# A change to a kernel

A Trainium2 kernel in raw Bass. Each change is traced through the code before it is run; then its result is given, and at the end why.

## The inputs

From the reference program:

~~~python
kernel_name = 'mk_metaformer_d2_conv_nhwc256_r4_e049c7'
~~~

The reference program's inputs, by name, type and shape:

~~~text
x: float32 [2, 32, 32, 64]
L0_conv_W_prep: float32 [64, 1280]
L0_conv_b_prep: float32 [1280]
L0_conv_intrinsic: float32 [8, 15, 15, 65]
L0_conv_W_fin: float32 [256, 64]
L0_conv_b_fin: float32 [64]
L0_ffn_gate_w: float32 [64, 8]
L0_ffn_gate_b: float32 [8]
L0_ffn_W1: float32 [8, 64, 128]
L0_ffn_b1: float32 [8, 128]
L0_ffn_W2: float32 [8, 128, 64]
L0_ffn_b2: float32 [8, 64]
L1_conv_weights: float32 [32, 32, 32, 32, 2]
L1_conv_pct: float32 [32, 33, 32]
L1_conv_w: float32 [32]
L1_ffn_router_w: float32 [8, 64]
L1_ffn_w1: float32 [8, 682, 64]
L1_ffn_w2: float32 [8, 64, 682]
L1_ffn_w3: float32 [8, 682, 64]
~~~

## The kernel

This version passes the check below. Parts that the changes do not touch are left out, as marked.

~~~python
from contextlib import ExitStack
import concourse.bass as bass
from concourse import mybir
ALU = mybir.AluOpType
ACT = mybir.ActivationFunctionType
F32 = mybir.dt.float32
F16 = mybir.dt.float16
I32 = mybir.dt.int32
AX_X = mybir.AxisListType.X
P = 128
B, HIMG, WIMG, C = 2, 32, 32, 64
NTOK = B * HIMG * WIMG
NT = NTOK // P
NG = 4
HD, WIN = 32, 8
PW = WIN * WIN
NW = NTOK // PW
REL = 2 * WIN - 1
BANK = 512
# ... lines 20 to 23 left out
def build(nc, inp, out):
    ctx = ExitStack()
    with ctx:
        def sb(name, shape, dt=F32):
            return ctx.enter_context(nc.sbuf_tensor(name, shape, dt))
        def sem(name):
            return ctx.enter_context(nc.semaphore(name))
        ARENA = sb("arena", [P, 199 * 256], F32)
        def at(off, cols, dt=F32):
# ... lines 33 to 37 left out
        XH = at(4 * K, NTOK, F16)
        XL = at(8 * K, NTOK, F16)
# ... lines 40 to 43 left out
        MF, NF = at(36 * K, NTOK), at(88 * K, NTOK)
        QF = [at(o * K, NTOK) for o in (44, 155)]
        KF = [at(o * K, NTOK) for o in (52, 36)]
        CC = at(60 * K, 4096).rearrange("p (c h b o) -> p c h b o", c=4, h=2, b=8)
        ET = at(76 * K, 1800).rearrange("p (t g y r) -> p t g y r", t=2, g=2, y=2)
        A2 = [at((96 + 4 * n) * K, 1024).rearrange("p (h k) -> p h k", h=2) for n in range(2)]
        C2 = at(115 * K, 4096).rearrange("p (h y i o) -> p h y i o", h=2, y=2, i=16)
        AB = at(131 * K, 4096).rearrange("p (h o b) -> p h o b", h=2, o=PW)
        V = [at(o * K, 2048).rearrange("p (b h d) -> p b h d", h=2, d=HD) for o in (147, 12)]
# ... lines 53 to 71 left out
        XT = at(4 * K, NTOK)
# ... lines 73 to 77 left out
        SX = at(108 * K, 8192).rearrange("p (m q n) -> p m q n", q=8, n=32)
        SXF = at(108 * K, 8192)
        stage = [at((112 + 3 * n) * K, 768) for n in range(4)]
        PRI = [at((140 + 8 * n) * K, 2048).rearrange("p (m b t) -> p m b t", b=2, t=32) for n in range(2)]
        pctr = at(76 * K, 1024).rearrange("p (m t) -> p m t", t=32)
        pctf = at(168 * K, 1024)[0:64, :].rearrange("p (m l) -> p m l", l=32)
        PCTW = at(156 * K, 2048).rearrange("p (m b l) -> p m b l", b=2, l=32)
        XF = at(164 * K, 2048).rearrange("p (m r i) -> p m r i", r=2, i=32)
# ... lines 86 to 105 left out
        before = RT[:, 144:208].rearrange("p (e f) -> p e f", e=8)
# ... lines 107 to 119 left out
        OR = at(128 * K, 32 * P, F16).rearrange("p (r c) -> p r c", r=P)
# ... lines 121 to 135 left out
        lg, eq, sc, l2, oh1, oh2, ex, cw = [at(24 * K + 512 * n, 128).rearrange("p (j e) -> p j e", e=8)
                                            for n in range(8)]
        ident = sb("ident", [P, P], F16)
        identF = sb("identF", [P, P])
        mask = sb("mask", [P, 16])
        bprep = sb("bprep", [P, 8])
        bfin = sb("bfin", [P, C])
        b2rep, B2R = sb("b2rep", [P, C]), sb("b2r", [P, 2 * C], F16)
        lane8, lane16, jmask = sb("lane8", [P, 8]), sb("lane16", [P, 16]), sb("jmask", [P, 4])
        small = sb("small", [P, 64])
        g0b, b1c, idxw = [small[:, 8 * n:8 * n + 8] for n in (2, 3, 4)]
# ... lines 147 to 155 stand in the diff
        var = sb("var", [P, NT])
        dev = sb("dev", [P, NT])
        PS = ctx.enter_context(nc.psum_tensor("ps", [P, 8 * BANK], F32))
        def bank(n, m=1):
            return PS[:, n * BANK:(n + m) * BANK]
        ld_x, ld_wp, ld_tbl, ld_small, st_out = sem("ld_x"), sem("ld_wp"), sem("ld_tbl"), sem("ld_small"), sem("st_out")
        vec, scratch_rdy = sem("vec_step"), sem("scratch_ready")
        ln_xc, ln_sq, ln_xn, ln_hi, ln_lo, ln_tp, xs_hi, xs_lo = [sem(s) for s in (
            "ln_centred", "ln_squared", "ln_normed", "ln_hi", "ln_lo", "ln_transposed", "xs_hi", "xs_lo")]
        wp_hi, wp_rdy, wf_hi, wf_rdy = [sem(s) for s in ("wprep_hi", "wprep_ready", "wfin_hi", "wfin_ready")]
        xw_hi, xw_lo, idf_rdy, cen_set, var_set, tbl_zero = [sem(s) for s in (
            "xw_hi", "xw_lo", "identf_ready", "cen_set", "var_set", "table_zeroed")]
        slot_rdy, out_act, out_dve = [sem(s) for s in ("slot_ready", "evicted_act", "evicted_dve")]
        c_out, ld_cc, ac_rdy = sem("c_written"), [sem(f"ld_cc{n}") for n in range(4)], sem("ac_ready")
        cen_rdy, st_rdy, s_kept, squared, var_rdy, val_rdy, o_read, o_hi, o_lo = [sem(s) for s in (
            "terms_centred", "scores_ready", "scores_kept", "scores_squared", "var_ready", "values_ready",
            "o_read", "o_hi", "o_lo")]
        k_summed, k_centred = sem("keys_summed"), sem("keys_centred")
        bfin_added, proj_rdy, x_rdy = sem("bfin_added"), sem("proj_ready"), sem("x_ready")
# ... lines 175 to 188 stand in the diff
        a_rdy, xf_rdy, b_rdy, sx_act, sx_dve, c_rdy, z_act, z_dve, d_rdy, yt_in, t_rdy, yt_rdy, e_rdy = [sem(n) for n in (
            "a_ready", "xf_ready", "b_ready", "sx_act", "sx_dve", "c_ready", "z_act", "z_dve", "d_ready", "y_whole",
            "t_ready", "yt_ready", "e_ready")]
        ys_hi = sem("ys_hi")
        w2_hi, w2_rdy, s_rdy = sem("w2_hi"), sem("w2_ready"), sem("silu_ready")
        hh_rdy, gg_rdy, gg_hi, gg_lo, yy_used, ys_rdy = [sem(n) for n in (
            "hh_ready", "gg_ready", "gg_hi", "gg_lo", "yy_used", "ys_ready")]
        ld_rt, st_init, st_rows, gathered = sem("ld_routing"), sem("st_init"), sem("st_rows"), [sem(f"gathered{n}") for n in range(4)]
        added = [sem("added_even"), sem("added_odd")]
        dst_rdy, kcol_set, ld_back, sum_rdy = sem("dst_ready"), sem("kcol_set"), [sem(f"ld_back{n}") for n in range(4)], sem("sum_ready")
        first_in = sem("first_in")
# ... lines 200 to 207 stand in the diff
            src = PS[32 * quad:32 * quad + 32, 0:1024].rearrange("p (m b q l) -> p m b q l", m=16, b=2, l=4)[:, :, :, :, g]
            dst = SX[32 * g:32 * g + 32, 16 * mh:16 * mh + 16, :, 4 * g + r:4 * g + 4:2]
# ... lines 210 to 215 stand in the diff
            src = bank(2 * g + s).bitcast(F16)[:, 0:BANK].rearrange("p (j b v) -> p j v b", j=4, v=8)
            dst = (XAh, XAl)[s]
            u0, half = 4 * (g % 2), g // 2
            return copy(bass.AP(dst.tensor, dst.offset + u0 * 256 + half * 16, [list(dst.ap[0]), [256, 4], [32, 8], [1, 16]]), src)
        def columns_win(copy, g, s):
            src = bank(2 * g + s).bitcast(F16)[:, 0:BANK].rearrange("p (j b v) -> p j b v", j=4, v=8)
# ... lines 222 to 236 stand in the diff
            return OT[hg].rearrange("p (j q) -> p j q", q=P)[:, (c // 2) * 8:(c // 2) * 8 + 8,
                                                            (c % 2) * 64:(c % 2) * 64 + 64]
        ORDER = [(x[0], int(x[1])) for x in (
            "m0 m1 m2 m3 v0 v1 c0 v2 c1 v3 c2 n0 c3 n1 a0 n2 a1 n3 q0 t0 k0 a2 t1 q1 a3 t2 k1 q2 t3 k2 q3 k3").split()]
        TYPE = {"n": 0, "q": 1, "k": 2, "m": 3}
# ... lines 242 to 255 left out
        parts = nc.dram_tensor("parts", (2 * (P + NTOK), C), F32).ap()
        block = ctx.enter_context(nc.Block())
        @block.sync
        def _(sp):
# ... lines 260 to 269 left out
            for y in range(2):
                for g in range(2):
                    src = bass.AP(bv.tensor, bv.offset + 128 * g + 32 * y, [[0, 64], [96 - 64 * y, 2], [1, 32]])
                    sp.dma_start(vbias[64 * y:64 * y + 64, g, :], src).then_inc(ld_small, 16)
            tables = inp["tables"].rearrange("p (n r) -> p n r", r=REL * REL)
            for q in range(4):
                rows = ET[32 * q:32 * q + 32, :, :, q % 2, :].rearrange("p t g r -> p (t g) r")
                sp.dma_start(rows, tables[32 * q:32 * q + 32]).then_inc(ld_tbl, 16)
            def c_round_trip(hg):
                for half in range(2):
                    sp.wait_ge(*outs(hg, ("c", 3, half)))
                for hp in range(2):
                    for g in range(4):
                        for y in range(2):
                            i0 = 64 * y + 16 * g
# ... lines 285 to 302 left out
            sp.wait_ge(x_rdy, 2)
            sp.dma_start(pctf.rearrange("p m l -> p (m l)"), inp["pctt"]).then_inc(ld_pc, 16)
            sp.dma_start(W2p.rearrange("p e c -> p (e c)"), inp["w2g"]).then_inc(ld_f0, 16)
            for n in range(16):
                if n >= 4:
                    sp.wait_ge(st_done, n - 3)
                sp.dma_start(stage[n % 4], inp["w13"][:, 768 * n:768 * (n + 1)]).then_inc(ld_st[n % 4], 16)
                if n == 3:
                    sp.dma_start(pctr.rearrange("p m t -> p (m t)"), inp["pctr"]).then_inc(ld_pc, 16)
                    sp.dma_start(GI.rearrange("p r n -> p (r n)"), inp["gi"]).then_inc(ld_gi, 16)
                if 4 <= n < 12:
                    load_weights(n - 4)
            sp.wait_ge(c_rdy, 4)
            sp.dma_start(w2f, inp["w2"]).then_inc(ld_w2, 16)
            sp.dma_start(RT, inp["routing"]).then_inc(ld_rt, 16)
            sp.dma_start(RT16, inp["routing16"]).then_inc(ld_rt, 16)
# ... lines 319 to 325 stand in the diff
                sp.wait_ge(added[n], 16 * ((NBLK + 1 - n) // 2))
            for q in range(4):
                for k in range(2):
                    rows = parts[k * (P + NTOK) + P:(k + 1) * (P + NTOK), :].rearrange("(p j) c -> p j c", p=P)
                    sp.dma_start(back[k][:, 4 * q:4 * q + 4, :], rows[:, 4 * q:4 * q + 4, :]).then_inc(ld_back[q], 16)
            for q in range(4):
                sp.wait_ge(sum_rdy, q + 1)
                sp.dma_start(out[P:, :].rearrange("(p j) c -> p j c", p=P)[:, 4 * q:4 * q + 4, :],
                             X[:, 4 * q:4 * q + 4, :]).then_inc(st_out, 16)
            sp.wait_ge(st_out, 64)
# ... lines 336 to 362 stand in the diff
                pe.wait_ge(xs_lo, NG)
                def project(o, kind, hg, k):
                    XX = (XAh, XAl) if kind in "nm" else (XH, XL)
                    col = TYPE[kind] * 256 + hg * P
                    for i, xs in enumerate(XX):
                        mm = pe.matmul(o, WP[:, col:col + P], xs[:, k * BANK:(k + 1) * BANK], start=(i == 0), stop=(i == 1))
# ... lines 369 to 379 left out
                def position_terms(kind, o, hg, t):
                    for n in range(4):
                        for g in range(4):
                            for hp in range(2):
                                rows = slice(64 * hp, 64 * hp + 64)
                                pos = 16 * t + 4 * n + g if kind == "a" else 16 * g + 4 * t + n
                                pi, pj = divmod(pos, 8)
                                src = (NF if kind == "a" else MF)[rows, pos * NW:(pos + 1) * NW]
# ... lines 388 to 391 left out
                                if kind == "a":
                                    dst = out_[:, n * P:(n + 1) * P]
                                else:
                                    dst = out_.rearrange("p (y i o) -> p y i o", y=2, i=4)[:, :, n, :]
# ... lines 396 to 457 left out
                def scores(cg):
# ... lines 459 to 464 left out
                    for b8 in range(8):
                        b = c * 8 + b8
                        for hp in range(2):
                            for y in range(2):
                                rows, yo = slice(64 * hp + 32 * y, 64 * hp + 32 * y + 32), y ^ hp
# ... lines 470 to 484 left out
                def values(cg):
# ... lines 486 to 494 left out
                    for b8 in range(8):
                        for hp in range(2):
                            for y in range(2):
                                yo = y ^ hp
                                rows = slice(64 * yo, 64 * yo + 64)
# ... lines 500 to 515 left out
                for j in range(NT):
# ... lines 517 to 520 left out
                    for hg in range(2):
                        ts = slice(j * P, (j + 1) * P)
                        for a, w in ((OTh, wfh), (OTl, wfh), (OTh, wfl)):
                            mm = pe.matmul(o, a[hg][:, ts], w[:, hg, :], start=(n == 0), stop=(n == 5))
                            n += 1
# ... lines 526 to 539 stand in the diff
                        pe.wait_ge(g_rdy, 2 * t)
                    for r in range(2):
                        rows = slice(64 * r, 64 * r + 64)
                        pe.matmul(bank(r), W1p[rows, e, :], XW(XT, f)[rows], start=True, stop=True).then_inc(h_rdy, 1)
                def gate_rows(t):
                    f, e = divmod(t, 8)
                    pe.wait_ge(spread_rdy, f + 1)
                    if t >= 1:
                        pe.wait_ge(gm_rdy, 2 * t)
                    for r in range(2):
                        rows = slice(64 * r, 64 * r + 64)
                        pe.matmul(bank(2 + r), sel[rows, e, :], spread[rows, f, :, :].rearrange("p j t -> p (j t)"),
                                  start=True, stop=True).then_inc(gb_rdy, 1)
                def outputs(t):
                    f, e = divmod(t, 8)
                    o = bank(4 + f)
                    pe.wait_ge(gm_rdy, 2 * t + 2)
                    if e == 0:
                        for s in range(2):
                            for r in range(2):
                                rows = slice(64 * r, 64 * r + 64)
# ... lines 561 to 574 left out
                pe.wait_ge(lg_read, 2)
# ... lines 576 to 580 left out
                pe.wait_ge(f0_rdy, 1)
                for t in range(16):
# ... lines 583 to 586 left out
                        outputs(t - 1)
                    if t == 9:
# ... lines 589 to 610 stand in the diff
                for m16 in range(16):
                    for mh in range(2):
                        m = 16 * mh + m16
                        mm = pe.matmul(PS[64 * mh:64 * mh + 64, m16 * 64:(m16 + 1) * 64],
                                       XF[:, m, :, :].rearrange("p r i -> p (r i)")[0:64],
# ... lines 616 to 619 left out
                for mb in range(4):
                    for m8 in range(8):
# ... lines 622 to 624 left out
                        for q in range(2):
                            for g in range(4):
                                lq = 2 * g + q
                                base = (m * 8 + lq) * 32 - 16 * q
                                mm = pe.matmul(bank(2 + mb)[32 * g:32 * g + 32, m8 * 64:(m8 + 1) * 64],
# ... lines 630 to 636 stand in the diff
                    for m8 in range(8):
                        m = 8 * mb + m8
                        o = bank((6, 7, 0, 1)[mb])[0:64, m8 * 64:(m8 + 1) * 64]
                        for n, c0 in ((0, 32), (1, 0)):
                            mm = pe.matmul(o, PRI[n][:, m, :, :].rearrange("p b t -> p (b t)"), Z3[:, m, c0:c0 + 64],
# ... lines 642 to 651 left out
                for n in range(2):
                    pe.wait_ge(yt_rdy, 2)
                    for og4 in (2 * n, 2 * n + 1):
                        for r in range(2):
                            for b in range(2):
                                for oh in range(2):
                                    q = 64 * b + 32 * oh
                                    mm = pe.matmul(bank(4 + n)[q:q + 32, (og4 % 2) * 256:(og4 % 2) * 256 + 256],
                                                   YT[:, 4 * oh + og4, r, 32 * b:32 * b + 32], GI[:, r, :],
# ... lines 661 to 669 stand in the diff
                for j in range(NT):
                    n = NT - j
                    mm = pe.matmul(bank(6)[:, 8 * (j + 1):8 * (NT + 1)].rearrange("p (j e) -> p j e", e=8), ones,
                                   picked[:, 8 * j:8 * j + 8].unsqueeze(1).broadcast_to([P, n, 8]), start=False,
                                   stop=(j == NT - 1))
# ... lines 675 to 682 left out
                pe.wait_ge(st_done, 16)
                expert, word = {}, [0]
                def transposes(b):
# ... lines 686 to 688 left out
                    dst = bank(4 + b % 2).bitcast(F16)
# ... lines 690 to 719 left out
                for b in range(NBLK + 2):
# ... lines 721 to 725 left out
                        outputs(b - 2, 1)
                    if b < NBLK:
# ... lines 728 to 746 stand in the diff
                for g in range(NG):
# ... lines 748 to 773 stand in the diff
            act.wait_ge(ld_small, LD_SMALL)
            norm(0, 8)
            act.copy(wfh[:], wff).then_inc(wf_hi, 1)
            def unit(hg, slot):
# ... lines 778 to 783 left out
                if kind in "nmqk":
                    dst = {"n": NF, "m": MF, "q": QF[hg], "k": KF[hg]}[kind]
                    ins = act.activation(XW(dst, k), o, ACT.Identity, bias=bcol(kind, hg))
                elif kind == "a":
                    ins = act.copy(A2[k % 2][:, half, :], o)
                else:
                    if hg and k == 0:
                        act.wait_ge(c_out, C_OUT)
                    ins = act.copy(C2[:, half, :, 4 * k:4 * k + 4, :].rearrange("p y i o -> p y (i o)"),
# ... lines 793 to 797 left out
            def std(cg):
# ... lines 799 to 801 left out
                act.activation(rsc[cg % 2], bank(7), ACT.Sqrt, bias=mask[:, 7:8]).then_inc(std_rdy, 1)
            def output_hi(cg):
                act.wait_ge(o_read, cg + 1)
                act.copy(ots(OTh, cg // 4, cg % 4), O32[cg % 2].rearrange("p (j t) -> p j t", t=64)).then_inc(o_hi, 1)
            for cg in range(8):
# ... lines 807 to 814 left out
                if cg >= 3:
                    act.wait_ge(val_rdy, cg - 2)
# ... lines 817 to 823 stand in the diff
            def expert_stage(n):
                act.wait_ge(ld_st[n % 4], 16 * (n // 4 + 1))
                act.copy(W13[:, n % 8, n // 8, :], stage[n % 4]).then_inc(st_hi, 1)
# ... lines 827 to 831 left out
            def ffn0_main():
                for t in range(16):
                    for it in (2 * t, 2 * t + 1):
                        e = t % 8
                        act.wait_ge(h_rdy, it + 1)
                        if it >= 6:
# ... lines 838 to 854 stand in the diff
                    ins = act.copy(*mixing(n))
                ins.then_inc(sx_act, 1)
                for mb in range(4):
                    act.wait_ge(c_rdy, mb + 1)
                    act.copy(Z3[:, 8 * mb:8 * mb + 8, 32:96],
                             bank(2 + mb).rearrange("p (m n) -> p m n", n=64)).then_inc(z_act, 1)
                act.wait_ge(xf_rdy, 4)
                for mb in (0, 2):
                    act.wait_ge(d_rdy, mb + 1)
                    act.copy(modes(mb), bank((6, 7, 0, 1)[mb])[0:64, :].rearrange("p (m n) -> p m n", n=64)).then_inc(yt_in, 1)
                act.wait_ge(t_rdy, 1)
                act.copy(YT[:, 0:4, :, :].rearrange("p g r n -> p (g r n)"), bank(2)).then_inc(yt_rdy, 1)
            def ffn1():
# ... lines 868 to 873 stand in the diff
                    if not (isinstance(b, int) and b < 2):
                        act.wait_ge(yy_used, 2 * b + half - 3)
                    act.copy(fh[2 * odd + half], f32[half]).then_inc(gg_hi, 1)
# ... lines 877 to 911 left out
        def _(pool):
# ... lines 913 to 936 left out
            for cg in range(8):
                if cg < 4:
                    add_terms(1, cg)
                if cg == 5:
# ... lines 941 to 957 stand in the diff
            pool.wait_ge(st_rows, 32)
# ... lines 959 to 975 left out
        def _(dve):
# ... lines 977 to 981 left out
            def rows(a, g):
# ... lines 983 to 985 left out
            def centre(L, groups):
                for g in groups:
                    link(dve.tensor_reduce(mu[:, 4 * g:4 * g + 4], rows(X, g), AX_X, ALU.add))
                    dve.scalar_tensor_tensor(rows(xc, g), wide(mu, g), -1.0 / C, rows(X, g), ALU.mult, ALU.add).then_inc(ln_xc, 1)
            def norm(L, centred_before=0):
                centre(L, range(centred_before, NG))
                for g in range(NG):
                    dve.wait_ge(ln_sq, NG * L + g + 1)
                    dve.tensor_reduce(var[:, 4 * g:4 * g + 4], rows(sq, g), AX_X, ALU.add).then_inc(ln_var, 1)
                for g in range(NG):
                    dve.wait_ge(ln_dev, NG * L + g + 1)
# ... lines 997 to 1015 stand in the diff
            for g in range(NG):
                dve.wait_ge(ln_tp, g + 1)
                columns_oi(dve.tensor_copy, g, 1).then_inc(xs_lo, 1)
            for g in range(NG):
                columns_win(dve.tensor_copy, g, 1).then_inc(xw_lo, 1)
            dve.tensor_copy(identF[:], ident[:]).then_inc(idf_rdy, 1)
# ... lines 1022 to 1033 left out
            def attention():
# ... lines 1035 to 1042 left out
                for hg in range(2):
                    for s, slot in enumerate(SLOTS):
# ... lines 1045 to 1049 left out
                        if kind == "t":
# ... lines 1051 to 1053 left out
                            ins = dve.tensor_tensor(AB[:, half, 16 * k:16 * k + 16, :], o.rearrange("p (o b) -> p o b", b=NW),
                                                    bb, ALU.add)
                        elif kind == "v":
                            bb = vbias[:, hg, :].unsqueeze(1).broadcast_to([P, 8, 64])
                            ins = dve.tensor_tensor(V[hg][:, 8 * k:8 * k + 8, :, :].rearrange("p b h d -> p b (h d)"),
                                                    o.rearrange("p (b n) -> p b n", b=8), bb, ALU.add)
                        elif kind == "c":
                            if hg and k == 0:
                                dve.wait_ge(c_out, C_OUT)
                            ins = dve.tensor_copy(C2[:, half, :, 4 * k:4 * k + 4, :].rearrange("p y i o -> p y (i o)"),
                                                  o.rearrange("p (y n) -> p y n", y=2))
                        else:
                            ins = dve.tensor_scalar(XW({"n": NF, "m": MF}[kind], k), o, bcol(kind, hg), None, ALU.add)
# ... lines 1067 to 1071 left out
                for cg in range(8):
# ... lines 1073 to 1081 left out
                    ins = dve.tensor_tensor(O32[cg % 2].rearrange("p (i w j) -> p w i j", i=8, w=8),
                                            bank(6 - cg % 2).rearrange(v, w=8, i=8), rsc[cg % 2].rearrange(v, w=8, i=8), ALU.mult)
                    ins.then_inc(o_read, 1)
                dve.wait_ge(bfin_added, 1)
                for n in range(2):
# ... lines 1087 to 1090 left out
                        ffn0_constants()
                    dve.wait_ge(x_rdy, n + 1)
# ... lines 1093 to 1108 stand in the diff
                iw = idxw.unsqueeze(1).broadcast_to([P, NT, 8])
                def first_largest(a, m, oh):
                    link(dve.tensor_tensor(eq, a, wide8(m[:]), ALU.is_equal))
                    link(dve.tensor_tensor(sc, eq, iw, ALU.mult))
                    link(dve.tensor_reduce(sm[:], sc, AX_X, ALU.max))
                    link(dve.tensor_tensor(oh, sc, wide8(sm[:]), ALU.is_equal))
                first_largest(lg, m1, oh1)
                yield
                f = "p j e -> p (j e)"
                link(dve.scalar_tensor_tensor(l2.rearrange(f), oh1.rearrange(f), -3e38, lg.rearrange(f), ALU.mult, ALU.add))
                link(dve.tensor_reduce(m2[:], l2, AX_X, ALU.max))
                yield
                first_largest(l2, m2, oh2)
                link(dve.tensor_tensor(eq, oh1, oh2, ALU.add))
                if n:
                    dve.tensor_copy(picked[:, 0:8 * NT], eq.rearrange("p j e -> p (j e)")).then_inc(pick_rdy, 1)
                yield
                dve.wait_ge(ex_rdy, n + 1)
                link(dve.tensor_reduce(sm[:], ex, AX_X, ALU.add))
                link(dve.reciprocal(sm[:], sm[:]))
                link(dve.tensor_tensor(ex, ex, wide8(sm[:]), ALU.mult))
                link(dve.tensor_tensor(cw, ex, eq, ALU.mult))
                if n:
                    link(dve.tensor_reduce(sm[:], cw, AX_X, ALU.add))
                    link(dve.tensor_scalar(sm[:], sm[:], 1e-9, None, ALU.add))
# ... lines 1134 to 1147 stand in the diff
                    gates = cw.rearrange("p (f j r) e -> p f r j e", f=2, r=2)[:, :, r, :, :]
                    dve.tensor_copy(cws[:, :, r, 0, :, :], gates).then_inc(cw_hi, 1)
# ... lines 1150 to 1153 left out
                for n in range(2):
                    row = bank(6).bitcast(F16)[:, n * P:(n + 1) * P].unsqueeze(1).broadcast_to([P, 4, P])
                    dve.tensor_tensor(spread[:, n, :, :], row, jmask[:].unsqueeze(2).broadcast_to([P, 4, P]),
                                      ALU.mult).then_inc(spread_rdy, 1)
                def gated(it):
                    dve.wait_ge(g_rdy, it + 1)
                    dve.wait_ge(gb_rdy, it + 1)
                    if it >= 4:
                        dve.wait_ge(y_used, it // 2 - 1)
                    dve.tensor_tensor(gp[it % 4], g32[it % 6], bank(2 + it % 2), ALU.mult).then_inc(gm_rdy, 1)
# ... lines 1164 to 1181 left out
                        add(0)
                keep(1)
# ... lines 1184 to 1194 stand in the diff
                    ins = dve.tensor_copy(*mixing(n))
                ins.then_inc(sx_dve, 1)
                for mb in range(4):
                    dve.wait_ge(z_act, mb + 1)
                    dve.tensor_scalar(Z3[:, 8 * mb:8 * mb + 8, 0:32], Z3[:, 8 * mb:8 * mb + 8, 64:96], -1.0, None,
                                      ALU.mult).then_inc(z_dve, 1)
                for mb in (1, 3):
                    dve.wait_ge(d_rdy, mb + 1)
                    dve.tensor_copy(modes(mb), bank((6, 7, 0, 1)[mb])[0:64, :].rearrange("p (m n) -> p m n", n=64)).then_inc(yt_in, 1)
                dve.wait_ge(t_rdy, 2)
                dve.tensor_copy(YT[:, 4:8, :, :].rearrange("p g r n -> p (g r n)"), bank(3)).then_inc(yt_rdy, 1)
                for n in range(2):
                    dve.wait_ge(e_rdy, n + 1)
                    dve.tensor_tensor(X[:, 8 * n:8 * n + 8, :], X[:, 8 * n:8 * n + 8, :],
                                      bank(4 + n).rearrange("p (j c) -> p j c", c=C), ALU.add).then_inc(x_rdy, 1)
# ... lines 1210 to 1223 stand in the diff
                link(dve.tensor_reduce(gate2, c32(prod), AX_X, ALU.add))
# ... lines 1225 to 1230 stand in the diff
                link(dve.tensor_reduce(nblk, above, AX_X, ALU.add))
                link(dve.tensor_tensor(partial, before, nblk.unsqueeze(1).broadcast_to([P, 8, 8]), ALU.mult))
                link(dve.tensor_reduce(first, partial, AX_X, ALU.add))
                r3 = rank[:, 0:8 * NT].rearrange("p (j e) -> p j e", e=8)
                link(dve.scalar_tensor_tensor(r3, first.unsqueeze(1).broadcast_to([P, NT, 8]), float(P), r3, ALU.mult, ALU.add))
                link(dve.tensor_tensor(prod.rearrange("p (k n) -> p k n", k=2), oh12,
                                       rank[:, 0:8 * NT].unsqueeze(1).broadcast_to([P, 2, P]), ALU.mult))
# ... lines 1238 to 1247 left out
                ins = dve.tensor_tensor(OR, numbers, pos_h.unsqueeze(1).broadcast_to([P, P, 32]), ALU.is_equal)
# ... lines 1249 to 1270 left out
                def columns(b, odd):
                    dve.wait_ge(tp_rdy, b + 1)
                    if not (isinstance(b, int) and b < 2):
                        dve.wait_ge(hh_rdy, 2 * b - 2)
                    dve.tensor_copy(xb[odd], bank(4 + odd).bitcast(F16)[:, 0:256]).then_inc(xb_rdy, 1)
# ... lines 1276 to 1321 left out
def kernel(**inputs):
# ... lines 1323 to 1326 left out
    I = {k: np.asarray(v) for k, v in inputs.items()}
    f32 = np.float32
    p = np.arange(128)
    arr = {}
# ... lines 1331 to 1377 left out
        sm[:, 48 + b] = p // 32 == b
    arr["small"] = sm
# ... lines 1380 to 1387 stand in the diff
        gi[q, :, 0, q] = cm * np.cos(ang.T)
        gi[q, :, 1, q] = -cm * np.sin(ang.T)
    arr["gi"] = gi.reshape(128, 512)
    pct = I["L1_conv_pct"]
    arr["pctr"] = pct[:, :32][p // 4].reshape(128, 1024)
    pt = pct[:, :32].transpose(2, 1, 0).reshape(32, 1024)
    arr["pctt"] = np.concatenate([pt, pt])
# ... lines 1395 to 1426 left out
~~~

## The check

Each version is built for the chip and then run in the instruction-level simulator with its race detector on. The run must end, and the outputs must be finite and agree with the reference within bounds. A version can fail by a data race, a semaphore race, a deadlock, NaN or inf, wrong values, a read of memory that it has not written, or a refusal by the build. The simulator fills memory that was never written with NaN and refuses most reads of bytes that still belong to an earlier tile.

## Change 1, to the kernel above

~~~diff
--- before.py
+++ after.py
@@ -147,9 +147,7 @@
         wlat, pmask, wb = small[:, 40:41], small[:, 42:46], small[:, 46:48]
         identf = sb("identf", [64, 64])
         scratch = sb("scratch", [P, 1])
-        GH = sb("gateH", [P, 16], F16)
-        GW = sb("gateW", [P, 16], F16)
-        FW = sb("dftw", [P, 64], F16)
+        FW = sb("dftw", [P, 64])
         m1, m2, sm = [sb(n, [P, NT]) for n in ("m1", "m2", "sm")]
         ones2 = sb("ones2", [2, P], F16)
         mu = sb("mu", [P, NT])
@@ -175,14 +173,14 @@
         ln_var, ln_dev, std_rdy, scale_rdy = [sem(s) for s in ("ln_var", "ln_dev", "std_ready", "scale_ready")]
         LD_SMALL, C_OUT, LD_F0 = 15 * 16, 16 * 16, 3 * 16
         XD = {1: 2, 2: 2 + 2, 3: 2 + 2 + 2}
-        HL = {0: 0, 2: NG, 3: 2 * NG}
+        HL = {0: 0, 3: NG}
         ld_f0, ld_wc, ld_gi, ld_pc, ld_st, ld_w2 = (sem("ld_f0"), [sem(f"ld_wc{n}") for n in range(8)], sem("ld_gi"),
                                                     sem("ld_pct"), [sem(f"ld_stage{n}") for n in range(4)], sem("ld_w2"))
-        b2_hi, f0_rdy, gh_hi = [sem(s) for s in ("ffn0_bias_hi", "ffn0_bias_ready", "gates_hi")]
+        b2_hi, f0_rdy = [sem(s) for s in ("ffn0_bias_hi", "ffn0_bias_ready")]
         lanes, lane_rdy, sel_rdy = sem("lanes_summed"), sem("lanes_ready"), sem("selectors_ready")
         cw_hi, cws_rdy, ct_rdy, spread_rdy, gb_rdy, gm_rdy, y_kept, fin_rdy = [sem(n) for n in (
             "gates_split_hi", "gates_split", "gates_transposed", "gates_spread", "gate_rows_ready", "gated", "y_kept", "y_turned")]
-        gw_rdy, st_hi, st_done, wb_rdy = sem("gate_weights_ready"), sem("stage_hi"), sem("stage_done"), sem("wb_ready")
+        st_hi, st_done, wb_rdy = sem("stage_hi"), sem("stage_done"), sem("wb_ready")
         lg_rdy, lg_read, ex_in, ex_rdy = sem("logits_ready"), sem("logits_read"), sem("exp_in"), sem("exp_ready")
         h_rdy, g_rdy, y_used = [sem(n) for n in ("h_ready", "g_ready", "y_used")]
         sx_zero, pri_rdy, pw_rdy = sem("sx_zero"), sem("pri_ready"), sem("pctw_ready")
@@ -200,8 +198,15 @@
         pick_rdy, rank_rdy, exp_rdy, map_in, map_rdy, row_rdy, gate_rdy, tp_rdy, xb_rdy = [sem(n) for n in (
             "picks_ready", "ranks_ready", "experts_ready", "map_in", "map_ready", "rows_ready", "gate_ready",
             "tp_ready", "xb_ready")]
-        def spectrum(k):
-            return XF[0:64].rearrange("p m r i -> p (m r) i")[:, :, 8 * k:8 * k + 8].rearrange("p n i -> p i n")
+        def spectrum(half, r):
+            i0 = 16 * half + r
+            return XF[0:64].rearrange("p m r i -> p (m r) i")[:, :, i0:i0 + 15:2].rearrange("p n i -> p i n")
+        def transposed(L, g):
+            dst, src = XT[:, 256 * g:256 * g + 256], bank(g)[:, 0:256]
+            if L != 2:
+                return dst, src
+            return (dst.rearrange("p (j o b t) -> p j o b t", j=2, o=2, b=2),
+                    src.rearrange("p (j b o t) -> p j o b t", j=2, b=2, o=2))
         def mixing(n):
             quad, g = n // 4, n % 4
             mh, r = quad // 2, quad % 2
@@ -210,6 +215,10 @@
             return dst.rearrange("p m q b -> p m b q"), src
         def modes(mb):
             return Y[0:64].rearrange("p r o m -> p (r o) m")[:, :, 8 * mb:8 * mb + 8].rearrange("p n m -> p m n")
+        def lbank(n, r):
+            return bank((7 if n == 0 else 7) - r)
+        def tile_logits(r):
+            return lg.rearrange("p (a r) e -> p a r e", r=2)[:, :, r, :]
         def bcol(kind, hg):
             return bprep[:, 2 * TYPE[kind] + hg:2 * TYPE[kind] + hg + 1]
         def columns_oi(copy, g, s):
@@ -222,15 +231,6 @@
             dst = (XH, XL)[s]
             u0, half = 4 * (g % 2), g // 2
             return copy(bass.AP(dst.tensor, dst.offset + half * 1024 + u0 * 8, [list(dst.ap[0]), [8, 4], [64, 16], [1, 8]]), src)
-        def columns(copy, L, g, s):
-            src = bank(2 * (g % 2) + s).bitcast(F16)[:, 0:BANK]
-            dst = (XH, XL)[s][:, g * BANK:(g + 1) * BANK]
-            if L != 2:
-                return copy(dst, src)
-            for b in range(2):
-                ins = copy(dst.rearrange("p (j o b t) -> p j o b t", j=4, o=2, b=2)[:, :, :, b, :],
-                           src.rearrange("p (j b o t) -> p j b o t", j=4, b=2, o=2)[:, :, b, :, :])
-            return ins
         def XW(xs, k):
             return xs[:, k * BANK:(k + 1) * BANK]
         def ots(OT, hg, c):
@@ -319,7 +319,7 @@
             sp.dma_start(numbers.rearrange("p r c -> p (r c)"), inp["numbers"]).then_inc(ld_rt, 16)
             sp.dma_start(rows_x[0:P, :], inp["zeros"].bitcast(F16)[0:P, 0:256]).then_inc(st_rows, 16)
             sp.dma_start(out[0:P, :], inp["zeros"][0:P, 0:C]).then_inc(st_init, 16)
-            sp.wait_ge(ln_lo, 3 * NG)
+            sp.wait_ge(ln_lo, HL[3] + NG)
             sp.dma_start(rows_x[P:, :].rearrange("(p j) n -> p j n", p=P),
                          xrow.rearrange("p j s n -> p j (s n)")).then_inc(st_rows, 16)
             for n in range(2):
@@ -336,27 +336,30 @@
             sp.wait_ge(st_init, 16)
         @block.tensor
         def _(pe):
-            def norm_transposes(L):
-                if L == 0:
-                    pe.wait_ge(ld_small, LD_SMALL)
+            def norm_transposes():
+                pe.wait_ge(ld_small, LD_SMALL)
                 for g in range(NG):
-                    pe.wait_ge(ln_lo, HL[L] + g + 1)
-                    if L and g >= 2:
-                        pe.wait_ge(xs_hi, NG * L + g - 1)
-                        pe.wait_ge(xs_lo, NG * L + g - 1)
+                    pe.wait_ge(ln_lo, g + 1)
                     for s in range(2):
-                        dst = bank((2 * g if L == 0 else 2 * (g % 2)) + s).bitcast(F16)
+                        dst = bank(2 * g + s).bitcast(F16)
                         for j in range(4):
                             mm = pe.transpose(dst[:, j * P:(j + 1) * P], xrow[:, 4 * g + j, s, :], ident[:])
                     mm.then_inc(ln_tp, 1)
-            def norm_transposes_f32():
+            def norm_transposes_f32(L):
                 for g in range(NG):
-                    pe.wait_ge(ln_xn, NG + g + 1)
+                    pe.wait_ge(ln_xn, NG * L + g + 1)
                     for j in range(2):
                         src = xc[:, 4 * g + 2 * j:4 * g + 2 * j + 2, :].rearrange("p j c -> p (j c)")
-                        mm = pe.transpose(bank(g // 2)[:, (g % 2) * 256 + j * P:(g % 2) * 256 + (j + 1) * P], src, identF[:])
-                    if g % 2:
-                        mm.then_inc(ln_tp, NG // 2)
+                        mm = pe.transpose(bank(g)[:, j * P:(j + 1) * P], src, identF[:])
+                    mm.then_inc(ln_tp, 1)
+            def logits(n):
+                pe.wait_ge(xs_hi, NG * (2 if n == 0 else 4))
+                for j in range(NT):
+                    r = j % 2
+                    rows = slice(64 * r, 64 * r + 64)
+                    mm = pe.matmul(lbank(n, r)[:, 8 * (j // 2):8 * (j // 2) + 8], XT[rows, (j // 2) * P:(j // 2 + 1) * P],
+                                   small[rows, 8 * n:8 * n + 8], start=True, stop=True)
+                mm.then_inc(lg_rdy, 1)
             def attention():
                 pe.wait_ge(wp_rdy, 1)
                 pe.wait_ge(xs_hi, NG)
@@ -526,14 +529,7 @@
                     if j % 8 == 7:
                         mm.then_inc(proj_rdy, 1)
             def ffn0():
-                pe.wait_ge(xs_hi, 2 * NG)
-                pe.wait_ge(xs_lo, 2 * NG)
-                for j in range(NT):
-                    r = j % 2
-                    rows = slice(64 * r, 64 * r + 64)
-                    mm = pe.matmul(bank(7 - r)[:, 8 * (j // 2):8 * (j // 2) + 8], XT[rows, (j // 2) * P:(j // 2 + 1) * P],
-                                   small[rows, 0:8], start=True, stop=True)
-                mm.then_inc(lg_rdy, 1)
+                logits(0)
                 def hidden(t):
                     f, e = divmod(t, 8)
                     if t >= 1:
@@ -589,22 +585,15 @@
                         turn(0)
                 outputs(15)
                 turn(1)
-            def logits(n, o):
-                for j in range(NT):
-                    for i, xs in enumerate((XH, XL)):
-                        mm = pe.matmul(o[:, 8 * j:8 * j + 8], xs[:, j * P:(j + 1) * P], GW[:, 8 * n:8 * n + 8],
-                                       start=(i == 0), stop=(i == 1))
-                mm.then_inc(lg_rdy, 1)
             def convolution():
                 pe.wait_ge(xs_hi, 3 * NG)
-                pe.wait_ge(xs_lo, 3 * NG)
-                for k in range(4):
-                    for i8 in range(8):
-                        i = 8 * k + i8
-                        col = (i % 16) * P + (i // 16) * 64
-                        for n, xs in enumerate((XH, XL)):
-                            mm = pe.matmul(bank(4 + k)[0:64, i8 * 64:(i8 + 1) * 64], xs[:, col:col + 64], FW[:],
-                                           start=(n == 0), stop=(n == 1))
+                for half in range(2):
+                    for jj in range(8):
+                        for r in range(2):
+                            rows = slice(64 * r, 64 * r + 64)
+                            col = jj * P + 64 * half
+                            mm = pe.matmul(bank(4 + 2 * half + r)[0:64, jj * 64:(jj + 1) * 64], XT[rows, col:col + 64],
+                                           FW[rows, :], start=True, stop=True)
                     mm.then_inc(a_rdy, 1)
                 pe.wait_ge(xf_rdy, 4)
                 pe.wait_ge(pw_rdy, 1)
@@ -630,7 +619,7 @@
                                                SXF[:, base:base + 32], WC[m // 4][:, m % 4, lq, :],
                                                start=(q == 0), stop=(q == 1))
                     mm.then_inc(c_rdy, 1)
-                pe.wait_ge(pri_rdy, 1)
+                pe.wait_ge(pri_rdy, 4)
                 for mb in range(4):
                     pe.wait_ge(z_act, mb + 1)
                     pe.wait_ge(z_dve, mb + 1)
@@ -661,9 +650,7 @@
                                                    start=(r == 0), stop=(r == 1))
                     mm.then_inc(e_rdy, 1)
             def ffn1():
-                pe.wait_ge(xs_hi, 4 * NG)
-                pe.wait_ge(xs_lo, 4 * NG)
-                logits(1, bank(7))
+                logits(1)
                 pe.wait_ge(pick_rdy, 1)
                 pe.wait_ge(ld_rt, 48)
                 pe.matmul(bank(6)[:, 0:(NT + 1) * 8], tri, picked, start=True, stop=False)
@@ -728,19 +715,21 @@
                         hidden(b, 1)
                     if 1 <= b <= NBLK:
                         outputs(b - 1, 0)
-            norm_transposes(0)
+            norm_transposes()
             attention()
-            norm_transposes_f32()
+            norm_transposes_f32(1)
             ffn0()
-            norm_transposes(2)
+            norm_transposes_f32(2)
             convolution()
-            norm_transposes(3)
+            norm_transposes_f32(3)
             ffn1()
         @block.scalar
         def _(act):
             def norm(L, eps):
                 act.activation(scratch[:], scratch[:], ACT.Sqrt)
                 for g in range(NG):
+                    if L == 2 and g == 2:
+                        legendre()
                     act.wait_ge(ln_xc, NG * L + g + 1)
                     act.activation(sq[:, 4 * g:4 * g + 4, :], xc[:, 4 * g:4 * g + 4, :], ACT.Square,
                                    scale=1.0 / 8).then_inc(ln_sq, 1)
@@ -748,26 +737,22 @@
                     act.wait_ge(ln_var, NG * L + g + 1)
                     act.activation(dev[:, 4 * g:4 * g + 4], var[:, 4 * g:4 * g + 4], ACT.Sqrt,
                                    bias=mask[:, eps:eps + 1]).then_inc(ln_dev, 1)
-                if L == 1:
-                    act.wait_ge(ln_tp, NG + 2)
-                    act.copy(XW(XT, 0), bank(0)).then_inc(xs_hi, 4)
+                if L:
+                    for g in range(NG):
+                        act.wait_ge(ln_tp, NG * L + g + 1)
+                        act.copy(*transposed(L, g)).then_inc(xs_hi, 1)
                     return
-                if L == 2:
-                    act.wait_ge(gm_rdy, 32)
-                    act.wait_ge(y_used, 16)
+                row_hi(0)
+                for g in range(NG):
+                    act.wait_ge(ln_tp, g + 1)
+                    columns_oi(act.copy, g, 0).then_inc(xs_hi, 1)
+                for g in range(NG):
+                    columns_win(act.copy, g, 0).then_inc(xw_hi, 1)
+            def row_hi(L):
                 for g in range(NG):
                     act.wait_ge(ln_xn, NG * L + g + 1)
                     src = xc[:, 4 * g:4 * g + 4, :].unsqueeze(2).broadcast_to([P, 4, 2, C])
                     act.copy(xrow[:, 4 * g:4 * g + 4, 0, :].rearrange("p j (n c) -> p j n c", n=2), src).then_inc(ln_hi, 1)
-                for g in range(NG):
-                    act.wait_ge(ln_tp, NG * L + g + 1)
-                    if L:
-                        columns(act.copy, L, g, 0).then_inc(xs_hi, 1)
-                    else:
-                        columns_oi(act.copy, g, 0).then_inc(xs_hi, 1)
-                if L == 0:
-                    for g in range(NG):
-                        columns_win(act.copy, g, 0).then_inc(xw_hi, 1)
             act.wait_ge(scratch_rdy, 1)
             act.wait_ge(ld_wp, 16)
             act.copy(WP[:], wpf).then_inc(wp_hi, 1)
@@ -817,7 +802,6 @@
                 act.copy(S_[cg % 3], bank(2 * (cg % 2), 2)).then_inc(s_kept, 1)
             std(7)
             output_hi(6)
-            act.copy(GH[:], small[:, 0:16]).then_inc(gh_hi, 1)
             act.wait_ge(ld_f0, 2 * 16)
             act.copy(B2R[:, 0:C], b2rep[:]).then_inc(b2_hi, 1)
             output_hi(7)
@@ -838,17 +822,19 @@
                             act.wait_ge(gm_rdy, it - 5)
                         act.activation(g32[it % 6], bank(it % 2), ACT.Gelu, bias=b1c[:, e:e + 1]).then_inc(g_rdy, 1)
                     expert_stage(t)
-            def convolution():
-                norm(2, 8)
+            def legendre():
+                act.wait_ge(gm_rdy, 32)
                 act.wait_ge(wb_rdy, 1)
                 act.wait_ge(ld_pc, 32)
                 for b in range(2):
                     ins = act.mul(PCTW[0:64, :, b, :], pctf, wb[0:64, b:b + 1])
                 ins.then_inc(pw_rdy, 1)
+            def convolution():
+                norm(2, 8)
                 act.wait_ge(pw_rdy, 1)
                 for k in (0, 2):
-                    act.wait_ge(a_rdy, k + 1)
-                    act.copy(spectrum(k), bank(4 + k)[0:64, :].rearrange("p (i n) -> p i n", i=8)).then_inc(xf_rdy, 1)
+                    act.wait_ge(a_rdy, k // 2 + 1)
+                    act.copy(spectrum(k // 2, 0), bank(4 + k)[0:64, :].rearrange("p (i n) -> p i n", i=8)).then_inc(xf_rdy, 1)
                 act.wait_ge(b_rdy, 1)
                 act.wait_ge(sx_zero, 1)
                 for n in range(8):
@@ -868,6 +854,9 @@
                 act.wait_ge(ld_w2, 16)
                 act.copy(W2hi, w2v).then_inc(w2_hi, 1)
                 norm(3, 7)
+                act.wait_ge(lg_rdy, 2)
+                act.copy(tile_logits(1), lbank(1, 1)[:, 0:64].rearrange("p (a e) -> p a e", e=8)).then_inc(lg_read, 1)
+                row_hi(3)
                 gates()
                 def high(b, odd, half):
                     act.wait_ge(gg_rdy, 2 * b + half + 1)
@@ -941,17 +930,23 @@
                     pool.wait_ge(lane_rdy, 1)
                     pool.tensor_copy(sel, lane8[:].unsqueeze(2).broadcast_to([P, 8, P])).then_inc(sel_rdy, 1)
                 output_lo(cg)
+            def parity(n, b):
+                pool.wait_ge(ld_pc, 32)
+                pool.tensor_scalar(PRI[n][:, :, b, :], pctr, pmask[:, 2 * n + b:2 * n + b + 1], None,
+                                   ALU.mult).then_inc(pri_rdy, 1)
             for n in range(16):
                 pool.wait_ge(st_hi, n + 1)
                 half = W13[64:P, n % 8, n // 8, :]
                 pool.tensor_tensor(half, stage[n % 4][64:P], half, ALU.subtract).then_inc(st_done, 1)
+                if n in (6, 11):
+                    pool.wait_ge(st_done, n + 1)
+                    parity(n // 8, 0)
+                    pool.wait_ge(pri_rdy, n // 8 + 1)
             pool.wait_ge(st_done, 16)
             pool.memset(SXF, 0.0).then_inc(sx_zero, 1)
-            pool.wait_ge(ld_pc, 32)
+            pool.wait_ge(ln_xn, 3 * NG)
             for n in range(2):
-                for b in range(2):
-                    ins = pool.tensor_scalar(PRI[n][:, :, b, :], pctr, pmask[:, 2 * n + b:2 * n + b + 1], None, ALU.mult)
-            ins.then_inc(pri_rdy, 1)
+                parity(n, 1)
             pool.wait_ge(w2_hi, 1)
             pool.tensor_tensor(W2lo, w2v, W2hi, ALU.subtract).then_inc(w2_rdy, 1)
             pool.wait_ge(row_rdy, 1)
@@ -997,19 +992,14 @@
                     link(dve.reciprocal(dev[:, 4 * g:4 * g + 4], dev[:, 4 * g:4 * g + 4]))
                     dve.wait_ge(ln_xc, NG * L + g + 1)
                     dve.tensor_tensor(rows(xc, g), rows(xc, g), wide(dev, g), ALU.mult).then_inc(ln_xn, 1)
-                if L == 1:
-                    dve.wait_ge(ln_tp, NG + 4)
-                    dve.tensor_copy(XW(XT, 1), bank(1)).then_inc(xs_lo, 4)
-                    return
+                if L == 0:
+                    row_lo(0)
+            def row_lo(L):
                 for g in range(NG):
                     dve.wait_ge(ln_hi, HL[L] + g + 1)
                     hi, lo = [xrow[:, 4 * g:4 * g + 4, s, :].rearrange("p j (n c) -> p j n c", n=2) for s in range(2)]
                     dve.tensor_tensor(lo, rows(xc, g).unsqueeze(2).broadcast_to([P, 4, 2, C]), hi,
                                       ALU.subtract).then_inc(ln_lo, 1)
-            def columns_lo(L):
-                for g in range(NG):
-                    dve.wait_ge(ln_tp, NG * L + g + 1)
-                    columns(dve.tensor_copy, L, g, 1).then_inc(xs_lo, 1)
             dve.wait_ge(ld_x, 16)
             norm(0)
             dve.wait_ge(ld_small, LD_SMALL)
@@ -1093,16 +1083,16 @@
                     centre(1, (2 * n, 2 * n + 1))
             def wide8(a):
                 return a.unsqueeze(2).broadcast_to([P, NT, 8])
-            def top_two(n, o):
+            def top_two(n):
                 dve.wait_ge(lg_rdy, n + 1)
                 if n == 0:
                     for r in range(2):
-                        dve.tensor_tensor(lg.rearrange("p (a r) e -> p a r e", r=2)[:, :, r, :],
-                                          bank(7 - r)[:, 0:64].rearrange("p (a e) -> p a e", e=8),
+                        dve.tensor_tensor(tile_logits(r),
+                                          lbank(0, r)[:, 0:64].rearrange("p (a e) -> p a e", e=8),
                                           g0b.unsqueeze(1).broadcast_to([P, 8, 8]), ALU.add).then_inc(lg_read, 1)
                 else:
-                    dve.tensor_copy(lg, o[:, 0:128].rearrange("p (j e) -> p j e", e=8)).then_inc(lg_read, 1)
-                dve.wait_ge(lg_read, n + 2)
+                    dve.tensor_copy(tile_logits(0), lbank(1, 0)[:, 0:64].rearrange("p (a e) -> p a e", e=8)).then_inc(lg_read, 1)
+                dve.wait_ge(lg_read, 2 * n + 2)
                 link(dve.tensor_reduce(m1[:], lg, AX_X, ALU.max))
                 dve.tensor_tensor(ex, lg, wide8(m1[:]), ALU.subtract).then_inc(ex_in, 1)
                 yield
@@ -1134,14 +1124,12 @@
                     link(dve.reciprocal(sm[:], sm[:]))
                     link(dve.tensor_tensor(cw, cw, wide8(sm[:]), ALU.mult))
             def ffn0_constants():
-                dve.wait_ge(gh_hi, 1)
-                dve.scalar_tensor_tensor(GW[:], GH[:], mask[:, 4:5], small[:, 0:16], ALU.mult, ALU.add).then_inc(gw_rdy, 1)
                 dve.tensor_scalar(wb, small[:, 48:50], wlat, TWO_PI / 64, ALU.mult, ALU.mult).then_inc(wb_rdy, 1)
                 dve.wait_ge(b2_hi, 1)
                 dve.tensor_tensor(B2R[:, C:2 * C], b2rep[:], B2R[:, 0:C], ALU.subtract).then_inc(f0_rdy, 1)
             def ffn0():
                 norm(1, centred_before=NG)
-                for _ in top_two(0, None):
+                for _ in top_two(0):
                     pass
                 dve.wait_ge(x_rdy, 2)
                 for r in range(2):
@@ -1184,11 +1172,10 @@
                 add(1)
             def convolution():
                 norm(2, centred_before=NG)
-                columns_lo(2)
                 dve.wait_ge(pw_rdy, 1)
                 for k in (1, 3):
-                    dve.wait_ge(a_rdy, k + 1)
-                    dve.tensor_copy(spectrum(k), bank(4 + k)[0:64, :].rearrange("p (i n) -> p i n", i=8)).then_inc(xf_rdy, 1)
+                    dve.wait_ge(a_rdy, k // 2 + 1)
+                    dve.tensor_copy(spectrum(k // 2, 1), bank(4 + k)[0:64, :].rearrange("p (i n) -> p i n", i=8)).then_inc(xf_rdy, 1)
                 dve.wait_ge(b_rdy, 1)
                 dve.wait_ge(sx_zero, 1)
                 for n in range(8, 16):
@@ -1210,14 +1197,12 @@
                 dve.wait_ge(x_rdy, XD[3])
             def ffn1():
                 norm(3)
-                dve.wait_ge(ln_lo, 3 * NG)
-                columns_lo(3)
                 dve.wait_ge(ld_rt, 48)
                 dve.memset(picked[:, 8 * NT:], 0.0)
                 dve.memset(second[:, 0:16], 0.0)
                 dve.memset(second[:, 16:32], float(P + NTOK)).then_inc(kcol_set, 1)
                 dve.wait_ge(kcol_set, 1)
-                list(top_two(1, bank(7)))
+                list(top_two(1))
                 c32 = lambda a: a.rearrange("p (c e) -> p c e", e=8)
                 link(dve.tensor_tensor(prod.rearrange("p (k n) -> p k n", k=2), oh12,
                                        cw.rearrange("p j e -> p (j e)").unsqueeze(1).broadcast_to([P, 2, P]), ALU.mult))
@@ -1225,6 +1210,7 @@
                 link(dve.tensor_copy(gate2h, gate2))
                 link(dve.tensor_tensor(gate_rest, gate2, gate2h, ALU.subtract))
                 dve.tensor_scalar(gate2l, gate_rest, 2048.0, None, ALU.mult)
+                row_lo(3)
                 dve.wait_ge(rank_rdy, 1)
                 link(dve.tensor_copy(rank, bank(6)[:, 0:(NT + 1) * 8]))
                 link(dve.tensor_tensor(above, rank[:, 8 * NT:].unsqueeze(2).broadcast_to([P, 8, 16]), k128, ALU.is_gt))
@@ -1380,8 +1366,7 @@
     n, mm = np.arange(64)[:, None], np.arange(32)[None]
     ang = 2 * np.pi * n * mm / 64
     F = np.stack([np.cos(ang), -np.sin(ang)], -1).reshape(64, 64).astype(f32)
-    Fh = F.astype(np.float16)
-    arr["dft"] = np.concatenate([Fh, (F - Fh.astype(f32)).astype(np.float16)])
+    arr["dft"] = np.concatenate([F, F])
     cm = np.where(np.arange(32) == 0, 1.0, 2.0)[:, None]
     gi = np.zeros((4, 32, 2, 4, 64), f32)
     for q in range(4):
~~~

### Trace

1. The diff in order.
- `GH`/`GW` go; `FW` becomes fp32; `gh_hi` and `gw_rdy` go. `HL` is `{0: 0, 3: NG}`.
- `spectrum(half, r)` strides `XF` by 2. `transposed` maps `bank(g)` to `XT`. `lbank` and `tile_logits` are new.
- `ln_lo` on sync waits 8.
- PE: fp32 transposes for L=1,2,3 use banks 0-3; `logits(n)` uses banks 7 and 6; convolution uses row tiles in banks 4-7; `pri_rdy` waits for 4.
- ACT: all of L>=1 is copied to `XT`; `row_hi` is split off; `legendre` moves inside `norm(2)`; ACT copies half of the second logits.
- Pool: `parity` is issued at n=6, n=11 and after `ln_xn` 12.
- DVE: `row_lo(3)` moves later; `lg_read` waits `2*n+2`.
- Host: `dft` becomes two fp32 copies.

2. Counts on `xs_hi`: L=0 gives 4 through `columns_oi`. L=1, 2 and 3 give four single increments each, ending at 8, 12 and 16. The waits are `NG` in attention, `NG * 2` = 8, `3*NG` = 12, and `NG * 4` = 16. `ln_tp` gains one per group, and ACT waits `NG*L+g+1`: 5..8, 9..12, 13..16. These meet. `xs_lo` is needed only at 4.

3. Counts on `ln_hi` and `ln_lo`: L=0 gives 4 of each and L=3 gives 4 more. `row_lo(3)` waits 5..8 and sync waits `HL[3] + NG` = 8. `lg_read`: two DVE increments for n=0, wait 2. For n=1 there is one from ACT and one from DVE, wait 4. Neither can begin before `lg_rdy` reaches 2, so PE's earlier wait for 2 cannot be met by the new increments.

4. Could the transposes overwrite unread banks? For L=1 banks 2 and 3 are new. `ln_xn` 5 needs DVE to have centred updated X after `x_rdy`; the projection has then been consumed, and the score banks were copied out earlier under `s_kept`. For L=2, `ln_xn` 9 follows every `gated` in DVE order, each after its `g_rdy`, so banks 0-3 are read. For L=3, `ln_xn` 13 follows the last X additions, hence `e_rdy`, `yt_rdy` and `yt_in`. These close through the semaphores.

5. `XT` covers columns 0..1023, that is 4 KiB from 4K, as `XW(XT, 0)` and `XW(XT, 1)` did. ACT rewrites it for L=2 after `ln_tp` 9, which PE raises after `hidden(15)`. The Trainium skill's TensorE page states that matmuls start and complete in program order, so removing `y_used` does not expose `XT`. For L=3 the same holds behind the convolution's matmuls.

6. Convolution indices. XT row 64r+c of pair jj is tile 2jj+r. `transposed(2, g)` reorders each 128 from (b,o,t) to (o,b,t). With half=0, jj=0, r=0 the column is 0 and i=0, in bank 4. With half=0, jj=5, r=1 the column is 640 and i=11, in bank 5. With half=1, jj=7, r=1 the column is 960 and i=31, in bank 7. `spectrum(1, 1)` takes 17,19,...,31, eight entries, matching jj. Old i used tile `i % 16` and o = `i // 16`, the same map. `F` stands on both 64-row halves. Each row tile has its own bank, which satisfies the PSUM rule on different row tiles.

7. `a_rdy` rises once per half. Readers k=0,1 wait 1 and k=2,3 wait 2; the last matmul of a half carries the increment. `xf_rdy` reaches 4. `XF` overlaps `pctf` from 168K, but both engines wait `pw_rdy` before writing the spectrum.

8. Is the four-dimensional copy legal? `transposed` gives the source free pattern j 128x2, o 32x2, b 64x2, t 1x32, which does not merge, while removed `columns` looped over b and kept three free dims. The Trainium skill's SBUF page describes an operand as a start address with step and count pairs in a 4-D tensor layout, partitions being counted separately. Four free pairs fit that account. The skill does not give ACTIVATE's own layout, so a residual build risk remains.

9. Logits. `small[rows, 8:16]` was the source of both halves of `GW`, so both row halves hold the gate. XT for L=3 is unpermuted; j=13 has r=1, a=6, bank 6 columns 48..55, and `tile_logits(1)` puts it at j=13. ACT writes odd tiles and DVE even tiles, disjoint bytes. `picked` follows `lg_read` 4, so PE's later write of bank 6 comes after ACT's read.

10. `row_hi(3)` now runs beside `top_two(1)`. The old xrow DMA already ran beside it, so xrow is apart from those buffers. `xc` must survive until `row_lo(3)`; its address is left out, as are those of `prod` and `picked`. No printed line overwrites it.

11. Pool. `parity(0,0)` at n=6 brings `pri_rdy` to 1, `parity(1,0)` at n=11 brings 2, and the two later ones bring 4. `pctr` was requested at n=3, before stage 6, so no cycle arises. `ln_xn` 12 needs ACT's `norm(2)`, which waits for `gm_rdy`, `wb_rdy` and `ld_pc`, none of them from later Pool work. PRI spans 140K..156K; V[0] and QF[1] are dead once ACT is in `ffn0_main`. Other tenants during FFN 0 are left out.

12. `legendre` writes 156K..164K after `gm_rdy` 32 but without `y_used` 16. If `gp` lay there, `outputs(15)` could still be reading it. Its address is left out. `wb_rdy` comes from the constants and `ld_pc` covers `pctf`; no cycle appears, since DVE's `gated` calls do not wait for ACT's squares.

13. Forecast: the printed counts, banks and index maps agree. The riskiest new access is the write of `PCTW` inside `norm(2)`, closed in print only by `act.wait_ge(gm_rdy, 32)`. Next is the four-dimensional ACT copy, supported by the 4-D layout. No certain fault was found, so a pass is more likely than not, with real doubt over hidden addresses.

Verdict before the run: it passes the check (chance of passing: 60 in 100).

### Result

The version passed the check.

## Why change 1 passed

A near version failed with a data race:

~~~text
RaceCondition: Serialization hazard (Pool instruction with Q7 core 0 reading SBUF partitions 64-79 then Pool instruction with Q7 core 4 reading SBUF partitions 64-79): the earlier instruction is Pool instruction #36 and engine Pool is only synchronized with Pool instructions through #32 when the current instruction issues; two Q7 cores both reading, or both writing, the same 16 SBUF partitions at the same time can corrupt data and hang the Pool engine (seen on trn2 hardware). Make the Pool engine wait for the earlier instruction's completion before it issues the current one.
Earlier instruction:
[cut]
~~~

From that version to this one:

~~~diff
--- before.py
+++ after.py
@@ -940,5 +940,7 @@
                 pool.tensor_tensor(half, stage[n % 4][64:P], half, ALU.subtract).then_inc(st_done, 1)
                 if n in (6, 11):
+                    pool.wait_ge(st_done, n + 1)
                     parity(n // 8, 0)
+                    pool.wait_ge(pri_rdy, n // 8 + 1)
             pool.wait_ge(st_done, 16)
             pool.memset(SXF, 0.0).then_inc(sx_zero, 1)
~~~

The easiest place to break was the Pool queue, where `parity(n // 8, 0)` now stands between the stage subtractions.

- `half = W13[64:P, n % 8, n // 8, :]` starts at partition 64, so core 0 serves partitions 64-79.
- `parity` reads `pctr` and writes `PRI[n]` from partition 0, so core 4 serves those same partitions.

`pool.wait_ge(st_done, n + 1)` waits for 7 at n=6 and 12 at n=11, so that round's subtraction has completed before the parity instruction issues. `pool.wait_ge(pri_rdy, n // 8 + 1)` waits for 1 and then 2, so the parity instruction has completed before the next subtraction.

The near version lacks exactly these two waits. Its message names "Q7 core 0 reading SBUF partitions 64-79 then" core 4 reading them. That order fits a subtraction followed by parity, likely the pair at n=6, and so the missing `st_done` wait. What happens with only the `pri_rdy` wait missing is not run.

The deciding rule comes from the message, with cores counted from the operand's start partition. The Trainium skill's GPSIMD page supports it: consecutive Pool instructions are no barrier between cores. It does not state the read-read hazard. The later `parity(n, 1)` calls and the memset of `SXF` all start at partition 0, and `pool.wait_ge(st_done, 16)` separates them from the last subtraction.

On a chip. No chip run of this version is shown, and a pass in the simulator leaves that open.

The trace in hindsight. The forecast was right, but no step reached the deciding place. Step 11 took the Pool hunk and checked counts, cycles and addresses; it never mapped cores to partitions or named the two new waits. Step 13 is false in "The riskiest new access is the write of `PCTW`": the near run fails at a Pool pair on partitions 64-79, which the `st_done` and `pri_rdy` waits close. The recounted semaphore totals in steps 2 and 3 and the index map in step 6 hold. Steps 10, 11 and 12 rested partly on left-out addresses, and step 8 on a guess about ACTIVATE's operand layout. The pass settles that the build accepts that copy and that the checker found no race over those addresses.

To carry over. When a Pool instruction is placed between others whose operands start at a different partition, map each one's Q7 cores from its own start partition.
